# A change to a kernel

A Trainium2 kernel in raw Bass. Each change is traced through the code before it is run; then its result is given, and at the end why.

## The inputs

From the reference program:

~~~python
kernel_name = 'mk_early_fusion_d1_tok_img1024_r4_aae693'
~~~

The reference program's inputs, by name, type and shape:

~~~text
x: float32 [64, 3, 96, 96]
txt: float32 [64, 77, 256]
L0_tok_W: float32 [256, 768]
L0_tok_b: float32 [256]
L0_tok_cls_token: float32 [1, 1, 256]
L0_tok_pos_enc: float32 [1, 37, 256]
L0_attn_W_in: float32 [256, 1024]
L0_attn_conv_w: float32 [512, 4]
L0_attn_conv_b: float32 [512]
L0_attn_W_x: float32 [512, 48]
L0_attn_W_dt: float32 [16, 512]
L0_attn_b_dt: float32 [512]
L0_attn_A_log: float32 [512, 16]
L0_attn_D: float32 [512]
L0_attn_W_out: float32 [512, 256]
L0_ffn_index_b: int32 [512]
L0_ffn_index_t: int32 [512]
L0_ffn_sw1: float32 [128, 256]
L0_ffn_sb1: float32 [128]
L0_ffn_sw2: float32 [128, 256]
L0_ffn_sb2: float32 [128]
L0_ffn_sw3: float32 [256, 128]
L0_ffn_sb3: float32 [256]
L0_ffn_s_ln_g: float32 [128]
L0_ffn_s_ln_b: float32 [128]
L0_ffn_sg_w: float32 [1, 256]
L0_ffn_sg_b: float32 [1]
L0_ffn_eg_w: float32 [8, 256]
L0_ffn_eg_b: float32 [8]
L0_ffn_exp_bias: float32 [8]
L0_ffn_ew1: float32 [8, 128, 256]
L0_ffn_eb1: float32 [8, 128]
L0_ffn_ew2: float32 [8, 128, 256]
L0_ffn_eb2: float32 [8, 128]
L0_ffn_ew3: float32 [8, 256, 128]
L0_ffn_eb3: float32 [8, 256]
L0_ffn_sel_ln_g: float32 [128]
L0_ffn_sel_ln_b: float32 [128]
~~~

## The kernel

This version passes the check below. Parts that the changes do not touch are left out, as marked.

~~~python
from contextlib import ExitStack
import concourse.bass as bass
from concourse import mybir
ALU = mybir.AluOpType
ACT = mybir.ActivationFunctionType
AX = mybir.AxisListType
F32 = mybir.dt.float32
I32 = mybir.dt.int32
P = 128
EPS = 1e-5
BIG = 1e30
A_TOP = -1e-26
ON_POOL = (1, 4, 6, 9, 13)
def fusion_kernel(nc, x_patches, txt_t, tok_w, tok_b, cls_t, pos_t, w_in, conv_w, conv_b, w_x, w_dt, b_dt,
# ... lines 15 to 17 left out
    SEQ = 2
    IMG = IMG2 // SEQ
    TXT = txt_t.shape[-1]
    T = 1 + IMG + TXT
    TOK = SEQ * T
    DM = out.shape[2]
    DC = DM // P
    DI = d_skip.shape[0] * d_skip.shape[1]
    CH = DI // P
    NQ = 4
    DQ = P // NQ
    J = P // DQ
    NI = a_log.shape[3]
    NS = NQ * NI
    UNITS = CH * NI
    UNIT = J * TOK
    TAPS = conv_w.shape[2]
    PAD = TAPS - 1
    R = w_dt.shape[0]
    H = sw3.shape[0]
    BATCH = GROUPS * SEQ
    ROWS = BATCH * T
    XRING, SLOTS, HRING = 8, 2, 4
# ... lines 41 to 43 left out
    E = gate_w.shape[2] - 1
# ... lines 45 to 47 left out
    u_scratch = nc.dram_tensor("u_scratch", (2, J, DQ, 2 * TOK), F32, kind="Internal").ap()
    delta_scratch = nc.dram_tensor("delta_scratch", (2, J, DQ, 2 * TOK), F32, kind="Internal").ap()
    h2_scratch = nc.dram_tensor("h2_scratch", (ROWS, DM), F32, kind="Internal").ap()
    h2_groups = h2_scratch.rearrange("(g s t) d -> g t s d", s=SEQ, t=T)
    out_groups = out.rearrange("(g s) t d -> g t s d", s=SEQ)
    out_rows = out.rearrange("b t d -> (b t) d")
    with ExitStack() as whole:
        def sem(name):
            return whole.enter_context(nc.semaphore(name))
        def sb_in(stack, name, shape, dt=F32):
            return stack.enter_context(nc.sbuf_tensor(name, shape, dt))
        psum = whole.enter_context(nc.psum_tensor("psum", [P, 8, 512], F32))
# ... lines 60 to 70 left out
        with ExitStack() as ctx:
            def sb(name, shape, dt=F32):
                return sb_in(ctx, name, shape, dt)
# ... lines 74 to 86 left out
            skip_w = sb("skip_w", [P, CH, P])
            wout = sb("wout", [P, CH, DM])
            w12 = sb("w12", [P, DC, 2 * H])
            b12 = sb("b12", [P, 2 * H])
            w3 = sb("w3", [P, DM])
            b3 = sb("b3", [P, DM])
            lng = sb("lng", [P, 1])
            lnb = sb("lnb", [P, 1])
# ... lines 95 to 101 stand in the diff
            xh = sb("xh", [P, 2, DC, TOK])
            sq = sb("sq", [P, DC, TOK])
            lnv = sb("lnv", [P, TOK])
            eps = sb("eps", [P, SEQ])
# ... lines 106 to 109 left out
            xs = sb("xs", [P, 2, CH, TOK])
            sz = sb("sz", [P, 2, CH, TOK])
            dbl = sb("dbl", [64, TOK])
            delta = sb("delta", [P, CH, TOK])
# ... lines 114 to 127 stand in the diff
            gate = sb("gate", [P, SEQ, H])
            vv = sb("vv", [P, SEQ, H])
            st3 = sb("st3", [P, SEQ, 6])
            mv3 = sb("mv3", [P, SEQ, 2])
# ... lines 132 to 140 stand in the diff
            flat = psum[:].rearrange("p b t -> p (b t)")
            YB, AB, BB, CB = 4, 5, 6, 7
# ... lines 143 to 149 stand in the diff
            h2_ps = psum[0:T, AB, 0:SEQ * DM].rearrange("p (s d) -> p s d", s=SEQ)
            f12_ps = psum[0:T, AB, 0:SEQ * 2 * H].rearrange("p (s d) -> p s d", s=SEQ)
            vt_ps = psum[:, AB, 0:TOK].rearrange("p (s t) -> p s t", s=SEQ)
# ... lines 153 to 159 stand in the diff
                return pair((CB, BB)[half])
            def dt_bank(half):
                return pair((AB, BB)[half])
            const_in = sem("const_in")
            const_pool = sem("const_pool")
            const_dve = sem("const_dve")
# ... lines 166 to 176 stand in the diff
            lnv_done = sem("lnv_done")
# ... lines 178 to 188 left out
            dbl_ev = sem("dbl_ev")
# ... lines 190 to 206 stand in the diff
            c_dve = sem("c_dve")
            c_pool = sem("c_pool")
            red_mm = sem("red_mm")
            y_done = sem("y_done")
# ... lines 211 to 220 stand in the diff
            f12_mm = sem("f12_mm")
            h2n_done = sem("h2n_done")
            th_done = sem("th_done")
            gate_done = sem("gate_done")
            v_done = sem("v_done")
            st3_done = sem("st3_done")
# ... lines 227 to 232 stand in the diff
            o_done = sem("o_done")
            out_out = sem("out_out")
            const_loads = [
# ... lines 236 to 238 left out
                (w12[:, :, 0:H], sw1), (w12[:, :, H:2 * H], sw2), (w3[:], sw3),
                (b12[:, 0:H], sb1.partition_broadcast(P)), (b12[:, H:2 * H], sb2.partition_broadcast(P)),
# ... lines 241 to 247 stand in the diff
                    e.wait_ge(semaphore, value)
            def runs(g):
                return not isinstance(g, int) or 0 <= g < GROUPS
# ... lines 251 to 264 left out
            with nc.Block() as block:
                @block.sync
                def _(sp):
                    def load_patches(g):
                        sp.dma_start(xp[:], x_patches[g]).then_inc(xp_in, 16)
# ... lines 270 to 283 stand in the diff
                            sp.dma_start(buf[q * DQ:(q + 1) * DQ, p].rearrange("p n t -> p (n t)"),
                                         rows.partition_broadcast(DQ)).then_inc(done, 16)
                    def body(i, r):
                        p = (r + 1) % 2
                        if runs(i + 3):
                            sp.wait_ge(tok_mm, i + 3)
                            load_patches(i + 3)
                        if runs(i + 1):
                            sp.wait_ge(dbl_ev, i + 2)
# ... lines 293 to 328 stand in the diff
                @block.tensor
                def _(pe):
                    def project(p, bank, at):
                        for c in range(2):
                            for k in range(DC):
                                mm = pe.matmul(bank[:, c], win[:, k, at + c * P:at + (c + 1) * P], xh[:, p, k],
                                               start=(k == 0), stop=(k == DC - 1))
                        return mm
                    def tokens(g):
                        pe.wait_ge(xp_in, 16 * (g + 1))
                        need(pe, xs_done, 2 * g)
                        for c in range(DC):
                            for k in range(FK):
# ... lines 342 to 353 stand in the diff
                            mm = pe.matmul(var_ps, mean_w[:], sq[:, k], start=(k == 0), stop=(k == DC - 1))
                        mm.then_inc(var_mm, 1)
# ... lines 356 to 391 left out
                    def proj_delta(g):
# ... lines 393 to 399 left out
                        for half in range(2):
                            for c in range(2):
                                mm = pe.matmul(dt_bank(half)[:, c], wdt[32:33 + R, (2 * half + c) * P:(2 * half + c + 1) * P],
                                               dbl[32:33 + R, :], start=True, stop=True)
# ... lines 404 to 421 stand in the diff
                            pe.wait_ge(o_done, g - 1)
                        for s in range(SEQ):
# ... lines 424 to 426 left out
                            for c in range(CH):
                                mm = pe.matmul(h2_ps[:, s], y[:, r % 2, c, s * T:(s + 1) * T], wout[:, c],
# ... lines 429 to 442 left out
                    def ffn_in(g):
# ... lines 444 to 448 left out
                        for s in range(SEQ):
                            for k in range(DC):
                                pe.matmul(f12_ps[:, s], x2t[:, k, s], w12[:, k], start=(k == 0), stop=False)
# ... lines 452 to 465 stand in the diff
                        for k in range(UNITS):
# ... lines 467 to 469 left out
                                tokens(i + 2)
# ... lines 471 to 479 stand in the diff
                                var(i + 2)
                            if k == 7 and runs(i - 1):
                                out_proj(i - 1, (r - 1) % HRING)
# ... lines 483 to 494 left out
                            if k == 14 and runs(i + 2):
# ... lines 496 to 520 stand in the diff
                            need(act, scan_done, v - SLOTS + 1)
# ... lines 522 to 533 stand in the diff
                        act.wait_ge(lnv_done, g + 1)
                        nc.scalar.activation(rstd_ps, lnv[:], ACT.Exp, scale=-0.5).then_inc(rstd_done, 1)
# ... lines 536 to 554 left out
                    def softplus_exp(g):
                        act.wait_ge(abs_done, 2 * g + 2)
                        nc.scalar.activation(soft[:], soft[:], ACT.Exp, scale=-1.0).then_inc(spe_done, 1)
# ... lines 558 to 575 stand in the diff
                        nc.scalar.activation(x2t[:], x2t_ps, ACT.Copy).then_inc(x2t_ev, 1)
# ... lines 577 to 582 stand in the diff
                    def body(i, r):
                        p = r % 2
                        for k in range(UNITS):
                            if runs(i):
                                exps(i, p, k)
                            if k == 1 and runs(i + 1):
# ... lines 589 to 600 stand in the diff
                                act.preload_act_table_set("natural_log_exp_and_others")
                            if k == 7 and runs(i + 1):
                                softplus_exp(i + 1)
                                softplus_ln(i + 1)
# ... lines 605 to 611 stand in the diff
                                x_out(i + 2, 0)
                            if k == 13 and runs(i + 2):
                                x_out(i + 2, 1)
                            if k == 13 and runs(i - 2):
# ... lines 616 to 623 stand in the diff
                    nc.scalar.activation(a_neg[:], a_neg[:], ACT.Exp).then_inc(const_act, 1)
# ... lines 625 to 630 stand in the diff
                    def scan(i, k):
                        v = UNITS * i + k
                        dve.wait_ge(exp_done, v + 1)
# ... lines 634 to 637 left out
                    def times_c(i, p, k):
                        if k in ON_POOL:
                            return
                        if k == ON_DVE[0]:
                            dve.wait_ge(c_in, 16 * NQ * (i + 1))
                        dve.wait_ge(scan_done, UNITS * i + k + 1)
# ... lines 644 to 663 stand in the diff
                        nc.vector.tensor_tensor(xh[:, p], xh[:, p], rstd_ps.unsqueeze(1).to_broadcast([P, DC, TOK]),
                                                ALU.mult).then_inc(xh_done, 1)
# ... lines 666 to 670 left out
                    def z_silu(g, p, half):
                        dve.wait_ge(zt_done, 2 * g + 1 + half)
                        nc.vector.scalar_tensor_tensor(out=sz[:, p, 2 * half:2 * half + 2], in0=z_tanh[:], scalar=1.0,
                                                       in1=pair(BB), op0=ALU.add, op1=ALU.mult).then_inc(sz_done, 1)
# ... lines 675 to 693 stand in the diff
                        ins.then_inc(mv2_done, 1)
# ... lines 695 to 702 left out
                    def ln3_stats(g):
                        dve.wait_ge(v_done, g + 1)
                        for s in range(SEQ):
                            ins = nc.vector.bn_stats(st3[0:T, s], vv[0:T, s])
                        ins.then_inc(st3_done, 1)
                    def ln3_ready(g):
                        dve.wait_ge(st3_done, g + 1)
                        need(dve, ve3_done, g)
                    def ln3_moments(g):
# ... lines 712 to 739 stand in the diff
                                image_tokens(i + 2, (r + 2) % HRING)
# ... lines 741 to 748 left out
                            if k == 15 and runs(i + 1):
# ... lines 750 to 768 stand in the diff
                        count[0] += 1
                        ins.then_inc(idx_step, 1)
# ... lines 771 to 787 left out
                    def const(ins):
                        done[0] += 1
                        ins.then_inc(const_dve, 1)
# ... lines 791 to 798 left out
                    for k in range(DC):
                        const(nc.vector.tensor_tensor(
                            h0[:, :, k].rearrange("p a (s t) -> p a s t", s=SEQ)[:, :, :, 0],
                            cls[:, k:k + 1].unsqueeze(2).to_broadcast([P, HRING, SEQ]),
                            pos[:, k, 0:1].unsqueeze(2).to_broadcast([P, HRING, SEQ]), ALU.add))
                    dve.wait_ge(const_act, 1)
                    const(nc.vector.tensor_scalar(a_neg[:], a_neg[:], -1.0, A_TOP, ALU.mult, ALU.min))
# ... lines 806 to 813 stand in the diff
                        dve.wait_ge(const_dve, done[0])
                        const(nc.vector.tensor_tensor(fold[:], fold[:], ident[:, q * DQ:(q + 1) * DQ], ALU.add))
# ... lines 816 to 822 left out
                    nc.vector.tensor_copy(w12[:], psum[:, 0, 0:2 * DM].rearrange("p (k h) -> p k h", k=DC)).then_inc(const_ev, 1)
# ... lines 824 to 829 stand in the diff
                    def dbu(i, p, k):
# ... lines 831 to 839 stand in the diff
                        if k == ON_POOL[0]:
                            pool.wait_ge(c_in, 16 * NQ * (i + 1))
                        pool.wait_ge(scan_done, UNITS * i + k + 1)
                        nc.gpsimd.tensor_tensor(xr[:, k % XRING], xr[:, k % XRING],
                                                cbc[:, p, k % NI].unsqueeze(1).to_broadcast([P, J, TOK]),
                                                ALU.mult).then_inc(c_pool, 1)
# ... lines 846 to 872 stand in the diff
                        q = 1 - p
                        for k in range(UNITS):
                            if runs(i) and k in ON_POOL:
                                times_c(i, p, k)
                            if k + LEAD < UNITS:
                                if runs(i):
# ... lines 879 to 902 stand in the diff
                    over_steps(pool, body)
        with ExitStack() as ctx:
            def sb(name, shape, dt=F32):
                return sb_in(ctx, name, shape, dt)
# ... lines 907 to 1216 left out
def kernel(**inputs):
# ... lines 1218 to 1224 left out
    B, C, HW, _ = a["x"].shape
    PATCH, SEQ = 16, 2
    S = HW // PATCH
    G = B // SEQ
    DM = a["tok_W"].shape[0]
    R = a["attn_W_dt"].shape[0]
    E, H, _ = a["ffn_ew1"].shape
# ... lines 1232 to 1257 left out
    T = 1 + S * S + a["txt"].shape[1]
# ... lines 1259 to 1262 left out
~~~

## The check

Each version is built for the chip and then run in the instruction-level simulator with its race detector on. The run must end, and the outputs must be finite and agree with the reference within bounds. A version can fail by a data race, a semaphore race, a deadlock, NaN or inf, wrong values, a read of memory that it has not written, or a refusal by the build. The simulator fills memory that was never written with NaN and refuses most reads of bytes that still belong to an earlier tile.

## Change 1, to the kernel above

~~~diff
--- before.py
+++ after.py
@@ -95,7 +95,8 @@
             ident = sb("ident", [P, P])
             fold = sb("fold", [P, DQ])
             mean_w = sb("mean_w", [P, P])
-            half_big = sb("half_big", [P, 2 * SEQ])
+            cent_d = sb("cent_d", [P, P])
+            neg_mean = sb("neg_mean", [P, P])
             neg_half = sb("neg_half", [P, SEQ])
             xp = sb("xp", [P, FK, IMG2])
             h0 = sb("h0", [P, HRING, DC, TOK])
@@ -114,14 +115,15 @@
             u = sb("u", [P, CH, TOK])
             bbc = sb("bbc", [P, 2, NI, TOK])
             cbc = sb("cbc", [P, 2, NI, TOK])
-            delta4 = sb("delta4", [P, 2, 2, J, 2, TOK])
-            u4 = sb("u4", [P, 2, 2, J, 2, TOK])
+            delta4 = sb("delta4", [P, 2, J, 2, TOK])
+            u4 = sb("u4", [P, 2, J, 2, TOK])
             xr = sb("xr", [P, XRING, J, TOK])
             y = sb("y", [P, 2, CH, TOK])
-            h2 = sb("h2", [P, SEQ, DM])
+            h2 = sb("h2", [P, 2, SEQ, DM])
+            plus = sb("plus", [P, T])
             st2 = sb("st2", [P, SEQ, 6])
             mv2 = sb("mv2", [P, SEQ, 2])
-            ve2 = sb("ve2", [P, SEQ])
+            lv2 = sb("lv2", [P, SEQ])
             rs2 = sb("rs2", [P, SEQ])
             x2t = sb("x2t", [P, DC, SEQ, T])
             h2n = sb("h2n", [P, SEQ, DM])
@@ -132,9 +134,7 @@
             ve3 = sb("ve3", [P, SEQ])
             rs3 = sb("rs3", [P, SEQ])
             vt = sb("vt", [P, SEQ, T])
-            ob = sb("ob", [P, 2, SEQ, DM])
-            cent_d = xr[:, 0, 0, 0:P]
-            neg_mean = xr[:, 0, 1, 0:P]
+            ob = sb("ob", [P, SEQ, DM])
             cent_h = xr[:, 0, 2, 0:P]
             lnb_row = xr[:, 0, 3, 0:P]
             gw3 = xr[:, 1].rearrange("p j t -> p (j t)")[:, 0:DM]
@@ -143,7 +143,6 @@
             def slot(k):
                 lo = (k % SLOTS) * 1024
                 return flat[:, lo:lo + UNIT]
-            y_ps = psum[:, YB, 0:TOK]
             def pair(bank):
                 return psum[:, bank, 0:2 * TOK].rearrange("p (c t) -> p c t", c=2)
             f3_ps = psum[0:T, AB, 0:SEQ * DM].rearrange("p (s d) -> p s d", s=SEQ)
@@ -153,7 +152,6 @@
             dbl_ps = psum[0:2 * NS + R, BB, 0:TOK]
             x2t_ps = psum[:, BB, 0:DC * TOK].rearrange("p (c s t) -> p c s t", c=DC, s=SEQ)
             tok_ps = psum[:, CB, 0:DC * IMG2].rearrange("p (c t) -> p c t", c=DC)
-            mean_ps = psum[:, CB, 0:TOK]
             var_ps = psum[:, CB, 0:TOK]
             rstd_ps = psum[:, CB, TOK:2 * TOK]
             def x_bank(half):
@@ -166,11 +164,12 @@
             const_act = sem("const_act")
             const_pe = sem("const_pe")
             const_ev = sem("const_ev")
+            bias_in = sem("bias_in")
             xp_in = sem("xp_in")
             txt_in = sem("txt_in")
             tok_mm = sem("tok_mm")
             img_done = sem("img_done")
-            mean_mm = sem("mean_mm")
+            cent_mm = sem("cent_mm")
             cent_done = sem("cent_done")
             sq_done = sem("sq_done")
             var_mm = sem("var_mm")
@@ -190,17 +189,16 @@
             bc_out = sem("bc_out")
             b_in = sem("b_in")
             c_in = sem("c_in")
-            delta_in = sem("delta_in")
-            u_in = sem("u_in")
+            delta_in = (sem("delta_in_lo"), sem("delta_in_hi"))
+            u_in = (sem("u_in_lo"), sem("u_in_hi"))
             dt_mm = sem("dt_mm")
             abs_done = sem("abs_done")
             spe_done = sem("spe_done")
             spl_done = sem("spl_done")
             delta_done = sem("delta_done")
-            u_out_s = sem("u_out_s")
-            delta_out_s = sem("delta_out_s")
+            u_out_s = (sem("u_out_lo"), sem("u_out_hi"))
+            delta_out_s = (sem("delta_out_lo"), sem("delta_out_hi"))
             u_done = sem("u_done")
-            mark_done = sem("mark_done")
             exp_done = sem("exp_done")
             dbu_done = sem("dbu_done")
             scan_done = sem("scan_done")
@@ -211,10 +209,9 @@
             h2_mm = sem("h2_mm")
             h2_ev = sem("h2_ev")
             h2_out = sem("h2_out")
-            h2b_done = sem("h2b_done")
             st2_done = sem("st2_done")
             mv2_done = sem("mv2_done")
-            ve2_done = sem("ve2_done")
+            lv2_done = sem("lv2_done")
             rs2_done = sem("rs2_done")
             x2t_mm = sem("x2t_mm")
             x2t_ev = sem("x2t_ev")
@@ -227,6 +224,7 @@
             mv3_done = sem("mv3_done")
             ve3_done = sem("ve3_done")
             rs3_done = sem("rs3_done")
+            vs_done = sem("vs_done")
             vt_mm = sem("vt_mm")
             vt_ev = sem("vt_ev")
             f3_mm = sem("f3_mm")
@@ -241,7 +239,7 @@
                 (b3[:], sb3.partition_broadcast(P)), (lng[:], s_ln_g), (lnb[:], s_ln_b),
             ]
             CONST_IN = 16 * len(const_loads)
-            CONST_POOL = 7
+            CONST_POOL = 9
             CONST_DVE = 14 + 2 * DC + CH * (2 + TAPS)
             def need(e, semaphore, value):
                 if not isinstance(value, int) or value > 0:
@@ -270,14 +268,27 @@
                     def load_text(g, r):
                         for s in range(SEQ):
                             sp.dma_start(h0[:, r, :, s * T + 1 + IMG:(s + 1) * T], txt_t[g, :, :, s]).then_inc(txt_in, 16)
-                    def keep(src, scratch, done):
-                        sp.dma_start(scratch.rearrange("h j d x -> (j d) h x"),
-                                     src[:].rearrange("p (h c) t -> p h (c t)", h=2)).then_inc(done, 16)
-                    def spread(scratch, dst, done):
+                    def keep_u(half):
+                        rows = u_scratch[half].rearrange("j d x -> (j d) x")
+                        sp.dma_start(rows, u[:, 2 * half:2 * half + 2].rearrange("p c t -> p (c t)")).then_inc(u_out_s[half], 16)
+                    def delta_rows(half):
+                        return delta_scratch[half].rearrange("j d (z t) -> (j d) z t", t=T)
+                    def keep_delta(half):
+                        sp.dma_start(delta_rows(half)[:, :, 1:],
+                                     delta[:, 2 * half:2 * half + 2].rearrange("p c (s t) -> p (c s) t", s=SEQ)[:, :, 1:]
+                                     ).then_inc(delta_out_s[half], 16)
+                    def spread(scratch, dst, half, done):
+                        rows = scratch[half].rearrange("j d x -> d j x")
                         for q in range(NQ):
-                            for half in range(2):
-                                sp.dma_start(dst[q * DQ:(q + 1) * DQ, half].rearrange("p j c t -> p j (c t)"),
-                                             scratch[half].rearrange("j d x -> d j x")).then_inc(done, 16)
+                            sp.dma_start(dst[q * DQ:(q + 1) * DQ, half].rearrange("p j c t -> p j (c t)"),
+                                         rows).then_inc(done[half], 16)
+                    def spread_half(g, half):
+                        need(sp, dbu_done, UNITS * (g - 1) + UNITS // 2 * (half + 1))
+                        need(sp, exp_done, UNITS * (g - 1) + UNITS // 2 * (half + 1))
+                        sp.wait_ge(u_out_s[half], 16 * (g + 1))
+                        spread(u_scratch, u4, half, u_in)
+                        sp.wait_ge(delta_out_s[half], 16 * (g + 2))
+                        spread(delta_scratch, delta4, half, delta_in)
                     def rows_out(buf, p, lo, done):
                         for q in range(NQ):
                             rows = bc_scratch[p, lo + q * NI:lo + (q + 1) * NI].rearrange("n t -> (n t)")
@@ -293,36 +304,39 @@
                             sp.dma_start(bc_scratch[p], dbl[0:2 * NS, :]).then_inc(bc_out, 16)
                         if runs(i - 3):
                             sp.wait_ge(o_done, i - 2)
-                            sp.dma_start(out_groups[i - 3], ob[0:T, p]).then_inc(out_out, 16)
+                            sp.dma_start(out_groups[i - 3], ob[0:T]).then_inc(out_out, 16)
                         if runs(i + 1):
                             need(sp, red_mm, UNITS * i)
                         if runs(i + 3):
                             need(sp, h2_mm, i)
-                            sp.wait_ge(mean_mm, i + 3)
+                            sp.wait_ge(cent_mm, i + 3)
                             load_text(i + 3, (r + 3) % HRING)
                         if runs(i + 1):
                             sp.wait_ge(bc_out, 16 * (i + 2))
                             rows_out(bbc, p, 0, b_in)
                             rows_out(cbc, p, NS, c_in)
-                            sp.wait_ge(u_done, 2 * i + 4)
-                            keep(u, u_scratch, u_out_s)
-                            sp.wait_ge(mark_done, 2 * i + 4)
-                            keep(delta, delta_scratch, delta_out_s)
-                            sp.wait_ge(u_out_s, 16 * (i + 2))
-                            spread(u_scratch, u4[:, p], u_in)
-                            sp.wait_ge(delta_out_s, 16 * (i + 2))
-                            spread(delta_scratch, delta4[:, p], delta_in)
-                        if runs(i - 3):
-                            sp.wait_ge(out_out, 16 * (i - 2))
+                            for half in range(2):
+                                sp.wait_ge(delta_done, 2 * i + 3 + half)
+                                keep_delta(half)
+                            for half in range(2):
+                                sp.wait_ge(u_done, 2 * i + 3 + half)
+                                keep_u(half)
+                            spread_half(i + 1, 0)
                         if runs(i - 1):
                             sp.wait_ge(h2_ev, i)
-                            sp.dma_start(h2_groups[i - 1], h2[0:T]).then_inc(h2_out, 16)
+                            sp.dma_start(h2_groups[i - 1], h2[0:T, p]).then_inc(h2_out, 16)
+                        if runs(i + 1):
+                            spread_half(i + 1, 1)
                     sp.dma_start(raw[:, 0], index_b).then_inc(idx_in, 16)
                     sp.dma_start(raw[:, 1], index_t).then_inc(idx_in, 16)
                     for dst, src in const_loads:
                         sp.dma_start(dst, src).then_inc(const_in, 16)
                     load_patches(0)
                     load_text(0, 0)
+                    sp.wait_ge(const_pool, CONST_POOL)
+                    for half in range(2):
+                        sp.dma_start(delta_scratch[half].rearrange("j d x -> (j d) x"),
+                                     delta[:, 2 * half:2 * half + 2].rearrange("p c t -> p (c t)")).then_inc(delta_out_s[half], 16)
                     over_steps(sp, body)
                     sp.wait_ge(h2_out, 16 * GROUPS)
                     sp.wait_ge(out_out, 16 * GROUPS)
@@ -342,12 +356,14 @@
                                 mm = pe.matmul(tok_ps[:, c], tokw[:, k, c * P:(c + 1) * P], xp[:, k],
                                                start=(k == 0), stop=(k == FK - 1))
                         mm.then_inc(tok_mm, 1)
-                    def mean(g, r):
+                    def center(g, r):
                         pe.wait_ge(img_done, g + 1)
                         pe.wait_ge(txt_in, 16 * SEQ * (g + 1))
-                        for k in range(DC):
-                            mm = pe.matmul(mean_ps, mean_w[:], h0[:, r, k], start=(k == 0), stop=(k == DC - 1))
-                        mm.then_inc(mean_mm, 1)
+                        for c in range(DC):
+                            for k in range(DC):
+                                mm = pe.matmul(pair(CB)[:, c], (cent_d if c == k else neg_mean)[:], h0[:, r, k],
+                                               start=(k == 0), stop=(k == DC - 1))
+                        mm.then_inc(cent_mm, 1)
                     def var(g):
                         pe.wait_ge(sq_done, g + 1)
                         for k in range(DC):
@@ -404,18 +420,18 @@
                             mm.then_inc(dt_mm, 1)
                     def reduce_states(i, r, k):
                         c, n = k // NI, k % NI
+                        y_ps = pair(YB)[:, c % 2]
+                        if k % (2 * NI) == 0:
+                            need(pe, y_done, CH // 2 * i + c // 2)
                         if n == 0:
-                            need(pe, y_done, CH * i + c)
-                            for j in range(J):
-                                pe.matmul(y_ps[j * DQ:(j + 1) * DQ], skip_w[:, c, j * DQ:(j + 1) * DQ], xs[:, r % 2, c],
-                                          start=True, stop=False)
+                            pe.matmul(y_ps, skip_w[:, c], xs[:, r % 2, c], start=True, stop=False)
                         product_done(pe, i, k)
                         for j in range(J):
                             mm = pe.matmul(y_ps[j * DQ:(j + 1) * DQ], fold[:], xr[:, k % XRING, j],
                                            start=False, stop=(n == NI - 1))
                         mm.then_inc(red_mm, 1)
                     def out_proj(g, r):
-                        pe.wait_ge(y_done, CH * (g + 1))
+                        pe.wait_ge(y_done, CH // 2 * (g + 1))
                         if runs(g + 2):
                             pe.wait_ge(delta_done, 2 * g + 5)
                         else:
@@ -452,14 +468,15 @@
                             mm = pe.matmul(f12_ps[:, s], ones[0:1, 0:T], b12[0:1], start=False, stop=True)
                         mm.then_inc(f12_mm, 1)
                     def v_turn(g):
-                        pe.wait_ge(v_done, g + 1)
+                        pe.wait_ge(vs_done, g + 1)
                         for s in range(SEQ):
                             mm = pe.transpose(vt_ps[:, s], vv[0:T, s], ident[0:T, 0:T])
                         mm.then_inc(vt_mm, 1)
-                    def ffn_out(g):
+                    def ffn_out(g, p):
                         pe.wait_ge(vt_ev, g + 1)
                         for s in range(SEQ):
-                            mm = pe.matmul(f3_ps[:, s], vt[:, s], w3[:], start=True, stop=True)
+                            pe.matmul(f3_ps[:, s], plus[0:T + 1], h2[0:T + 1, p, s], start=True, stop=False)
+                            mm = pe.matmul(f3_ps[:, s], vt[:, s], w3[:], start=False, stop=True)
                         mm.then_inc(f3_mm, 1)
                     def body(i, r):
                         p = r % 2
@@ -471,9 +488,11 @@
                             if k == 1 and runs(i + 1):
                                 proj_bcdt(i + 1, 1 - p)
                             if k == 1 and runs(i + 2):
-                                mean(i + 2, (r + 2) % HRING)
+                                center(i + 2, (r + 2) % HRING)
+                            if k == 0 and runs(i - 3):
+                                v_turn(i - 3)
                             if k == 1 and runs(i - 3):
-                                ffn_out(i - 3)
+                                ffn_out(i - 3, 1 - p)
                             if k == 3 and runs(i + 1):
                                 proj_delta(i + 1)
                             if k == 7 and runs(i + 2):
@@ -496,25 +515,26 @@
                                 convolve(i + 2, 1)
                             if k == 15 and runs(i + 1):
                                 proj_z(i + 1, 1 - p, 1)
-                            if k == 13 and runs(i - 2):
-                                v_turn(i - 2)
                     pe.wait_ge(const_in, CONST_IN)
                     pe.wait_ge(const_pool, CONST_POOL)
                     pe.wait_ge(const_dve, CONST_DVE)
                     for o in range(DC):
                         for k in range(DC):
-                            pe.matmul(psum[:, 0, o * 2 * H:(o + 1) * 2 * H], (cent_d if o == k else neg_mean), w12[:, k],
+                            pe.matmul(psum[:, 0, o * 2 * H:(o + 1) * 2 * H], (cent_d if o == k else neg_mean)[:], w12[:, k],
                                       start=(k == 0), stop=(k == DC - 1))
                     pe.matmul(psum[:, 1, 0:DM], cent_h, gw3, start=True, stop=True)
                     pe.matmul(psum[:, 1, DM:2 * DM], lnb_row, w3[:], start=True, stop=True).then_inc(const_pe, 1)
                     pe.wait_ge(const_ev, 3)
+                    pe.wait_ge(bias_in, 16 * 2 * SEQ)
                     over_steps(pe, body)
                 @block.scalar
                 def _(act):
                     def exps(i, p, k):
                         c, n, v = k // NI, k % NI, UNITS * i + k
                         if k == 0:
-                            act.wait_ge(delta_in, 32 * NQ * (i + 1))
+                            act.wait_ge(delta_in[0], 16 * NQ * (i + 1))
+                        if k == UNITS // 2:
+                            act.wait_ge(delta_in[1], 16 * NQ * (i + 1))
                         back = (k - SLOTS) % UNITS
                         step = i if k >= SLOTS else i - 1
                         if back in ON_POOL:
@@ -522,12 +542,14 @@
                         else:
                             need(act, c_dve, N_DVE * step + ON_DVE.index(back) + 1)
                         for j in range(J):
-                            ins = nc.scalar.activation(slot(k)[:, j * TOK:(j + 1) * TOK], delta4[:, p, c // 2, j, c % 2], ACT.Exp,
+                            ins = nc.scalar.activation(slot(k)[:, j * TOK:(j + 1) * TOK], delta4[:, c // 2, j, c % 2], ACT.Exp,
                                                        scale=a_neg[:, c, j, n:n + 1])
                         ins.then_inc(exp_done, 1)
-                    def square(g, p):
-                        act.wait_ge(cent_done, g + 1)
-                        nc.scalar.activation(sq[:], xh[:, p], ACT.Square).then_inc(sq_done, 1)
+                    def center_out(g, p):
+                        act.wait_ge(cent_mm, g + 1)
+                        nc.scalar.activation(xh[:, p], pair(CB), ACT.Copy).then_inc(cent_done, 1)
+                    def square(g):
+                        nc.scalar.activation(sq[:], pair(CB), ACT.Square).then_inc(sq_done, 1)
                     def rstd_out(g):
                         act.wait_ge(var_mm, g + 1)
                         nc.scalar.activation(lnv[:], var_ps, ACT.Ln, bias=eps[:, 0:1]).then_inc(lnv_done, 1)
@@ -558,18 +580,21 @@
                     def softplus_ln(g):
                         act.wait_ge(spe_done, g + 1)
                         nc.scalar.activation(soft[:], soft[:], ACT.Ln, bias=1.0).then_inc(spl_done, 1)
-                    def h2_copy(g):
+                    def h2_copy(g, p):
                         act.wait_ge(h2_mm, g + 1)
                         need(act, h2_out, 16 * g)
-                        need(act, h2b_done, g)
-                        need(act, h2n_done, g)
-                        need(act, st2_done, g)
-                        nc.scalar.activation(h2[0:T], h2_ps, ACT.Copy).then_inc(h2_ev, 1)
-                    def h2_scale(g):
+                        need(act, f3_mm, g - 1)
+                        nc.scalar.activation(h2[0:T, p], h2_ps, ACT.Copy).then_inc(h2_ev, 1)
+                    def ln2_rstd(g):
+                        act.wait_ge(mv2_done, g + 1)
+                        nc.scalar.activation(lv2[0:T], mv2[0:T, :, 1], ACT.Ln, bias=eps[0:T, 0:1]).then_inc(lv2_done, 1)
+                        act.wait_ge(lv2_done, g + 1)
+                        nc.scalar.activation(rs2[0:T], lv2[0:T], ACT.Exp, scale=-0.5).then_inc(rs2_done, 1)
+                    def h2_scale(g, p):
                         act.wait_ge(rs2_done, g + 1)
                         need(act, x2t_mm, g)
                         for s in range(SEQ):
-                            ins = nc.scalar.activation(h2n[0:T, s], h2[0:T, s], ACT.Copy, scale=rs2[0:T, s:s + 1])
+                            ins = nc.scalar.activation(h2n[0:T, s], h2[0:T, p, s], ACT.Copy, scale=rs2[0:T, s:s + 1])
                         ins.then_inc(h2n_done, 1)
                     def x2t_copy(g):
                         act.wait_ge(x2t_mm, g + 1)
@@ -577,6 +602,15 @@
                     def ffn_tanh(g):
                         act.wait_ge(f12_mm, g + 1)
                         nc.scalar.activation(gate[0:T], f12_ps[:, :, 0:H], ACT.Tanh, scale=0.5).then_inc(th_done, 1)
+                    def v_scale(g):
+                        act.wait_ge(rs3_done, g + 1)
+                        for s in range(SEQ):
+                            ins = nc.scalar.activation(vv[0:T, s], vv[0:T, s], ACT.Copy, scale=rs3[0:T, s:s + 1])
+                        ins.then_inc(vs_done, 1)
+                    def out_copy(g):
+                        act.wait_ge(f3_mm, g + 1)
+                        need(act, out_out, 16 * g)
+                        nc.scalar.activation(ob[0:T], f3_ps, ACT.Copy).then_inc(o_done, 1)
                     def vt_copy(g):
                         act.wait_ge(vt_mm, g + 1)
                         nc.scalar.activation(vt[:], vt_ps, ACT.Copy).then_inc(vt_ev, 1)
@@ -589,12 +623,18 @@
                                 x_gate(i + 1, 1)
                             if k == 2 and runs(i):
                                 z_gate(i, 1)
+                            if k == 1 and runs(i - 3):
+                                vt_copy(i - 3)
                             if k == 3 and runs(i - 3):
-                                vt_copy(i - 3)
+                                out_copy(i - 3)
+                            if k == 0 and runs(i - 3):
+                                v_scale(i - 3)
                             if k == 4 and runs(i + 1):
                                 dbl_copy(i + 1)
-                            if k == 6 and runs(i + 2):
-                                square(i + 2, p)
+                            if k == 4 and runs(i + 2):
+                                center_out(i + 2, p)
+                            if k == 5 and runs(i + 2):
+                                square(i + 2)
                             if k == 6 and runs(i + 1):
                                 softplus_abs(i + 1)
                             if k == 5:
@@ -605,7 +645,7 @@
                             if k == 9 and runs(i + 2):
                                 rstd_out(i + 2)
                             if k == 12 and runs(i - 1):
-                                h2_copy(i - 1)
+                                h2_copy(i - 1, 1 - p)
                             if k == 11 and runs(i - 2):
                                 x2t_copy(i - 2)
                             if k == 12 and runs(i + 2):
@@ -616,8 +656,10 @@
                                 ffn_tanh(i - 2)
                             if k == 14 and runs(i + 2):
                                 x_gate(i + 2, 0)
+                            if k == 13 and runs(i - 1):
+                                ln2_rstd(i - 1)
                             if k == 14 and runs(i - 1):
-                                h2_scale(i - 1)
+                                h2_scale(i - 1, 1 - p)
                             if k == 15 and runs(i + 1):
                                 z_gate(i + 1, 0)
                     act.wait_ge(const_in, CONST_IN)
@@ -625,6 +667,9 @@
                     act.wait_ge(const_pool, CONST_POOL)
                     act.wait_ge(const_dve, CONST_DVE)
                     act.wait_ge(const_ev, 3)
+                    for half in range(2):
+                        for s in range(SEQ):
+                            act.dma_start(h2[T:T + 1, half, s], b3[0:1]).then_inc(bias_in, 16)
                     over_steps(act, body)
                 @block.vector
                 def _(dve):
@@ -644,20 +689,17 @@
                         nc.vector.tensor_tensor(xr[:, k % XRING], slot(k).rearrange("p (j t) -> p j t", j=J),
                                                 cbc[:, p, k % NI].unsqueeze(1).to_broadcast([P, J, TOK]),
                                                 ALU.mult).then_inc(c_dve, 1)
-                    def y_out(g, p, c):
-                        dve.wait_ge(red_mm, UNITS * g + NI * (c + 1))
+                    def y_out(g, p, half):
+                        dve.wait_ge(red_mm, UNITS * g + 2 * NI * (half + 1))
                         need(dve, h2_mm, g - 1)
-                        nc.vector.tensor_tensor(y[:, p, c], y_ps, sz[:, p, c], ALU.mult).then_inc(y_done, 1)
+                        nc.vector.tensor_tensor(y[:, p, 2 * half:2 * half + 2], pair(YB), sz[:, p, 2 * half:2 * half + 2],
+                                                ALU.mult).then_inc(y_done, 1)
                     def image_tokens(g, r):
                         dve.wait_ge(tok_mm, g + 1)
                         nc.vector.tensor_tensor(
                             h0[:, r].rearrange("p c (s t) -> p c s t", s=SEQ)[:, :, :, 1:1 + IMG],
                             tok_ps.rearrange("p c (s t) -> p c s t", s=SEQ),
                             pos[:, :, 1:].unsqueeze(2).to_broadcast([P, DC, SEQ, IMG]), ALU.add).then_inc(img_done, 1)
-                    def center(g, r):
-                        dve.wait_ge(mean_mm, g + 1)
-                        nc.vector.tensor_tensor(xh[:, r % 2], h0[:, r], mean_ps.unsqueeze(1).to_broadcast([P, DC, TOK]),
-                                                ALU.subtract).then_inc(cent_done, 1)
                     def normalize(g, p):
                         dve.wait_ge(rstd_done, g + 1)
                         dve.wait_ge(cent_done, g + 1)
@@ -675,19 +717,19 @@
                     def delta_out(g):
                         dve.wait_ge(spl_done, g + 1)
                         for half in range(2):
-                            need(dve, mark_done, 2 * g)
-                            need(dve, delta_in, 32 * NQ * g)
+                            need(dve, u_done, 2 * g)
+                            need(dve, delta_in[half], 16 * NQ * g)
                             nc.vector.scalar_tensor_tensor(out=delta[:, 2 * half:2 * half + 2], in0=dt_bank(half), scalar=0.0,
                                                            in1=soft[:, 2 * half:2 * half + 2], op0=ALU.max,
                                                            op1=ALU.add).then_inc(delta_done, 1)
-                    def ln2_stats(g):
+                    def ln2_stats(g, p):
                         dve.wait_ge(h2_ev, g + 1)
                         for s in range(SEQ):
-                            ins = nc.vector.bn_stats(st2[0:T, s], h2[0:T, s])
+                            ins = nc.vector.bn_stats(st2[0:T, s], h2[0:T, p, s])
                         ins.then_inc(st2_done, 1)
                     def ln2_ready(g):
                         dve.wait_ge(st2_done, g + 1)
-                        need(dve, ve2_done, g)
+                        need(dve, lv2_done, g)
                     def ln2_moments(g):
                         for s in range(SEQ):
                             ins = nc.vector.bn_aggr(mv2[0:T, s], st2[0:T, s])
@@ -712,28 +754,20 @@
                         for s in range(SEQ):
                             ins = nc.vector.bn_aggr(mv3[0:T, s], st3[0:T, s])
                         ins.then_inc(mv3_done, 1)
-                    def ffn_residual(g, p):
-                        dve.wait_ge(f3_mm, g + 1)
-                        dve.wait_ge(h2b_done, g + 1)
-                        dve.wait_ge(rs3_done, g + 1)
-                        for s in range(SEQ):
-                            ins = nc.vector.scalar_tensor_tensor(out=ob[0:T, p, s], in0=f3_ps[:, s], scalar=rs3[0:T, s:s + 1],
-                                                                 in1=ob[0:T, p, s], op0=ALU.mult, op1=ALU.add)
-                        ins.then_inc(o_done, 1)
                     def body(i, r):
                         p = r % 2
                         q = 1 - p
                         for k in range(UNITS):
-                            if k == 2 and runs(i - 3):
-                                ln3_ready(i - 3)
+                            if k == 15 and runs(i - 2):
+                                ln3_ready(i - 2)
                             if k == 12 and runs(i - 1):
                                 ln2_ready(i - 1)
                             if runs(i):
                                 scan(i, k)
                             if k == 0 and runs(i - 1):
-                                y_out(i - 1, q, CH - 1)
-                            if runs(i) and k % NI == 0 and k > 0:
-                                y_out(i, p, k // NI - 1)
+                                y_out(i - 1, q, 1)
+                            if k == 8 and runs(i):
+                                y_out(i, p, 0)
                             if k == 1 and runs(i + 1):
                                 x_silu(i + 1, q, 1)
                             if k == 3 and runs(i + 2):
@@ -750,19 +784,15 @@
                                 z_silu(i + 1, q, 0)
                             if runs(i):
                                 times_c(i, p, k)
-                            if k == 2 and runs(i - 3):
-                                ln3_moments(i - 3)
-                            if k == 4 and runs(i + 2):
-                                center(i + 2, (r + 2) % HRING)
-                            if k == 4 and runs(i - 3):
-                                ffn_residual(i - 3, q)
+                            if k == 15 and runs(i - 2):
+                                ln3_moments(i - 2)
                             if k == 11 and runs(i - 1):
-                                ln2_stats(i - 1)
+                                ln2_stats(i - 1, q)
                             if k == 12 and runs(i - 1):
                                 ln2_moments(i - 1)
                             if k == 13 and runs(i - 2):
                                 ffn_gate(i - 2)
-                            if k == 14 and runs(i - 2):
+                            if k == 13 and runs(i - 2):
                                 ln3_stats(i - 2)
                     count = [0]
                     def index(ins):
@@ -806,8 +836,8 @@
                     const(nc.vector.tensor_scalar(gw3, w3[:], lng[:, 0:1], None, ALU.mult))
                     const(nc.vector.tensor_copy(lnb_row, lnb[:, 0:1].to_broadcast([P, P])))
                     dve.wait_ge(const_pool, CONST_POOL)
-                    const(nc.vector.tensor_tensor(cent_d, ident[:], mean_w[:], ALU.subtract))
-                    const(nc.vector.tensor_scalar(neg_mean, mean_w[:], -1.0, None, ALU.mult))
+                    const(nc.vector.tensor_tensor(cent_d[:], ident[:], mean_w[:], ALU.subtract))
+                    const(nc.vector.tensor_scalar(neg_mean[:], mean_w[:], -1.0, None, ALU.mult))
                     const(nc.vector.tensor_scalar(cent_h, ident[:], -1.0 / H, None, ALU.add))
                     const(nc.vector.tensor_tensor(fold[:], ident[:, 0:DQ], ident[:, DQ:2 * DQ], ALU.add))
                     for q in range(2, NQ):
@@ -824,6 +854,8 @@
                     nc.vector.tensor_copy(w3[:], psum[:, 1, 0:DM]).then_inc(const_ev, 1)
                     nc.vector.tensor_tensor(b3[:], psum[:, 1, DM:2 * DM], b3[:], ALU.add).then_inc(const_ev, 1)
                     dve.wait_ge(const_ev, 3)
+                    for half in range(2):
+                        dve.wait_ge(delta_out_s[half], 16)
                     over_steps(dve, body)
                 @block.gpsimd
                 def _(pool):
@@ -831,9 +863,11 @@
                         c, n, v = k // NI, k % NI, UNITS * i + k
                         if k == 0:
                             pool.wait_ge(b_in, 16 * NQ * (i + 1))
-                            pool.wait_ge(u_in, 32 * NQ * (i + 1))
+                            pool.wait_ge(u_in[0], 16 * NQ * (i + 1))
+                        if k == UNITS // 2:
+                            pool.wait_ge(u_in[1], 16 * NQ * (i + 1))
                         need(pool, red_mm, v - XRING + 1)
-                        nc.gpsimd.tensor_tensor(xr[:, k % XRING], u4[:, p, c // 2, :, c % 2],
+                        nc.gpsimd.tensor_tensor(xr[:, k % XRING], u4[:, c // 2, :, c % 2],
                                                 bbc[:, p, n].unsqueeze(1).to_broadcast([P, J, TOK]),
                                                 ALU.mult).then_inc(dbu_done, 1)
                     def times_c(i, p, k):
@@ -846,27 +880,13 @@
                     def u_out(g, p, half):
                         lo, hi = 2 * half, 2 * half + 2
                         pool.wait_ge(delta_done, 2 * g + 1 + half)
-                        need(pool, u_in, 32 * NQ * g)
+                        need(pool, u_in[half], 16 * NQ * g)
                         nc.gpsimd.tensor_tensor(u[:, lo:hi], delta[:, lo:hi], xs[:, p, lo:hi], ALU.mult).then_inc(u_done, 1)
-                        pool.wait_ge(u_done, 2 * g + 1 + half)
-                        nc.gpsimd.tensor_tensor(delta[:, lo:hi].rearrange("p c (s t) -> p (c s) t", s=SEQ)[:, :, 0],
-                                                half_big[:], half_big[:], ALU.add).then_inc(mark_done, 1)
-                    def ln2_pow(g):
-                        pool.wait_ge(mv2_done, g + 1)
-                        nc.gpsimd.tensor_tensor(ve2[0:T], mv2[0:T, :, 1], eps[0:T], ALU.add).then_inc(ve2_done, 1)
-                        pool.wait_ge(ve2_done, g + 1)
-                        need(pool, h2n_done, g)
-                        nc.gpsimd.tensor_tensor(rs2[0:T], ve2[0:T], neg_half[0:T, 0:SEQ], ALU.pow).then_inc(rs2_done, 1)
-                    def residual_bias(g, p):
-                        pool.wait_ge(h2_ev, g + 1)
-                        need(pool, out_out, 16 * (g - 1))
-                        nc.gpsimd.tensor_tensor(ob[0:T, p], h2[0:T], b3[0:T].unsqueeze(1).to_broadcast([T, SEQ, DM]),
-                                                ALU.add).then_inc(h2b_done, 1)
                     def ln3_pow(g):
                         pool.wait_ge(mv3_done, g + 1)
                         nc.gpsimd.tensor_tensor(ve3[0:T], mv3[0:T, :, 1], eps[0:T], ALU.add).then_inc(ve3_done, 1)
                         pool.wait_ge(ve3_done, g + 1)
-                        need(pool, o_done, g)
+                        need(pool, vs_done, g)
                         nc.gpsimd.tensor_tensor(rs3[0:T], ve3[0:T], neg_half[0:T, 0:SEQ], ALU.pow).then_inc(rs3_done, 1)
                     def body(i, r):
                         p = r % 2
@@ -879,24 +899,23 @@
                                     dbu(i, p, k + LEAD)
                             elif runs(i + 1):
                                 dbu(i + 1, q, k + LEAD - UNITS)
-                            if k == 2 and runs(i - 3):
-                                ln3_pow(i - 3)
+                            if k == 15 and runs(i - 2):
+                                ln3_pow(i - 2)
                             if k == 7 and runs(i + 1):
                                 u_out(i + 1, q, 0)
                                 u_out(i + 1, q, 1)
-                            if k == 11 and runs(i - 1):
-                                residual_bias(i - 1, q)
-                            if k == 12 and runs(i - 1):
-                                ln2_pow(i - 1)
                     nc.gpsimd.memset(ident[:], 0.0).then_inc(const_pool, 1)
                     nc.gpsimd.memset(mean_w[:], 1.0 / DM).then_inc(const_pool, 1)
                     nc.gpsimd.memset(neg_half[:], -0.5).then_inc(const_pool, 1)
-                    nc.gpsimd.memset(half_big[:], 0.5 * BIG).then_inc(const_pool, 1)
+                    nc.gpsimd.memset(delta[:], BIG).then_inc(const_pool, 1)
+                    nc.gpsimd.memset(plus[:], 1.0).then_inc(const_pool, 1)
                     nc.gpsimd.memset(xi[:], 0.0).then_inc(const_pool, 1)
                     nc.gpsimd.memset(eps[:], EPS).then_inc(const_pool, 1)
-                    pool.wait_ge(const_pool, 6)
+                    pool.wait_ge(const_pool, 7)
                     nc.gpsimd.affine_select(out=ident[:], in_=ident[:], compare_op=ALU.not_equal, fill=1.0, base=0,
                                             pattern=[[-1, P]], channel_multiplier=1).then_inc(const_pool, 1)
+                    pool.wait_ge(const_pool, 8)
+                    nc.gpsimd.tensor_copy(plus[0:T], ident[0:T, 0:T]).then_inc(const_pool, 1)
                     pool.wait_ge(const_in, CONST_IN)
                     pool.wait_ge(const_dve, CONST_DVE)
                     pool.wait_ge(const_ev, 3)
~~~

### Trace

1. The diff in order.
- Tiles: `cent_d`, `neg_mean` own tiles; `half_big` gone; `delta4`, `u4`, `ob` single; `h2` double; `plus`, `lv2` new.
- PSUM: `y_ps` becomes halves of `pair(YB)`; `mean_ps` goes; `center` fills `pair(CB)`.
- Semaphores: `bias_in`, `cent_mm`, `lv2_done`, `vs_done` new; `delta_in`, `u_in`, `u_out_s`, `delta_out_s` per half; `mark_done`, `h2b_done`, `ve2_done` gone; `CONST_POOL` 9.
- SP: `keep_u`, `keep_delta`, `spread_half`, initial BIG write.
- PE: `center`, one skip matmul, `v_turn` at k=0 of the next step, residual through `plus`.
- ACT: `center_out`, `square`, `ln2_rstd`, `v_scale`, `out_copy`, bias DMAs.
- DVE: `y_out` by half, LN3 work moved. Pool: mark, `ln2_pow` and `residual_bias` removed, `ln3_pow` moved.

2. Sizes: the two-column banks and `ON_POOL` indices give CH=4, NI=4, UNITS=16, DC=2. UNIT = 8T must fit 1024, so T ≤ 128. `plus[0:T + 1]` needs T < 128; `kernel` gives T = 1 + S*S + text. SBUF falls: `delta4` and `u4` each lose half, far more than the added tiles.

3. Pool constants: ident, mean_w, neg_half, delta, plus, xi, eps make 7; `wait_ge(const_pool, 7)`; affine_select 8; wait 8; `plus` copy 9. This matches 9, and the copy over `plus[0:T]` follows its memset. Row T stays 1.0. Closed.

4. Is the BIG scratch ordered? SP waits const_pool 9, then writes both halves, `delta_out_s[half]` = 16. DVE waits 16 per half before its steps, so `delta_out(0)` cannot overwrite `delta` early. `keep_delta(0)` waits `delta_done`, which follows that DVE wait, so the two DRAM writes are ordered. It writes `[:, :, 1:]` of four blocks of T; t=0 keeps 1e30. Group g ends at 16(g+2), the value `spread_half` waits. Exp of at most -1e-26 times 1e30 = -1e4 is 0, finite.

5. Single `u4`, `delta4`: `spread_half(g, 0)` waits dbu_done and exp_done 16(g-1)+8, `half 1` 16g. Units 0..7 use c//2=0, 8..15 use 1. For g=0 the values are -8 and 0, skipped; for g=1, 8 and 16. Each half gets four DMAs, 64 per group; readers wait 64(i+1) at k=0 and k=8. Pool reaches unit 8 only after the u_in[1] wait. All readers of the old bytes are done.

6. Scratch reuse: `delta_out(g)` waits delta_in[half] 64g and u_done 2g, so the earlier keep, spread and u product are over. `u_out(g)` waits u_in[half] 64g. The DMA page of the Trainium skill says two in-flight DMAs sharing a semaphore can mix counts; here the four of one half are always awaited in full before that half's next four can be issued. Closed.

7. Can SP stall? Body i waits half 0 at 16i+8, then h2_ev i (ACT k=12), then 16i+16. The next step's first need is `delta_in[0]`, already issued; unit 8 needs half 1, which depends only on step i. No cycle.

8. YB: c=0 starts column half 0, c=1 starts half 1. The PSUM page of the Trainium skill says a first_mm clears bits over the bank, not data; c=0 is finished by then. PE waits y_done 2i at k=0 and 2i+1 at k=8; `y_out(i,p,0)` waits red_mm 16i+8 and runs before DVE `times_c(8)`. Last half waits 16(i+1) in the next step's k=0. `out_proj` waits 2(g+1). No reader overlaps a writer.

9. CB: `center` waits img_done, so tok_ps has been read. c==k uses I-1/DM, else -1/DM: h0 minus mean. `center_out` waits cent_mm; `square` follows on ACT in queue order from the same PSUM; `var` waits sq_done before writing CB. `xh[:, p]` was last read by PE projections, which complete before cent_mm. `sq` was read by var(g-1), awaited in `rstd_out`. Closed.

10. `h2` parity: h2_copy(i-1) uses 1-p, SP uses (r+1)%2, the same; ffn_out(i-3) also 1-p. `need(act, f3_mm, g - 1)` frees group g-2's buffer; its store is covered by h2_out 16g. Row T: four ACT DMAs after const_ev 3 read finished b3; PE waits 64. `plus` transposed times `h2[0:T + 1]` yields h2+b3; start=True, then the vt product adds. Legal fp32 shapes if T<128.

11. LN2 on ACT: lv2 and rs2 each have a wait between write and read. mv2 reuse waits lv2_done g. rs2(g) overwrites after x2t_copy(g-1) at k=11, whose x2t_mm implies h2n_done(g-1). DVE k=12 moments depend on exps(12), not on ACT past ln2_rstd at k=13.

12. LN3 chain: gate and stats k=13, moments k=15, pow k=15, v_scale k=0 next step, v_turn k=0, vt_copy k=1, ffn_out k=1, out_copy k=3. rs3 reuse waits vs_done g. Overwriting `vv` in ffn_gate lies behind th_done, and ACT passed vt_mm at k=1 before that tanh. st3, ve3 reuse follow the same chain.

13. Does ACT k=1 or k=3 close a cycle? vt_copy needs PE k=0: possibly tokens(i+2), which wants xs_done 2(i+2), from x_silu(i+1,1), DVE k=1, from x_gate at ACT k=1, printed before vt_copy. out_copy at k=3 needs PE k=1: center wants image_tokens, DVE k=3, which needs exps(3), issued first in ACT k=3, and z_gate, k=2. No cycle in printed lines.

14. AB: v_turn(i-3) follows vs_done, hence f12 was read; ffn_out waits vt_ev. proj_delta must wait for f3's evacuation; its guard is in lines 393 to 399, left out. o_done keeps its meaning and count, and out_proj's `else` branch waits o_done g-1. ob reuse waits out_out 16g; its store waits o_done.

15. Forecast: nothing printed breaks. The riskiest new access is the single `delta4`/`u4` overwrite, closed by the dbu_done and exp_done waits in `spread_half`; next is ACT's k=3 wait, closed by exps preceding it. Remaining doubt lies in unseen lines around AB and in T. A pass is expected.

Verdict before the run: it passes the check (chance of passing: 82 in 100).

### Result

The version passed the check.

## Why change 1 passed

A near version deadlocked:

~~~text
DeadlockException: Deadlock detected!
simulate(): machine quiescent with 46 timeline(s) still parked — deadlock:
  core 0 I-1537: parked on SemWait { wait: SyncWait { sync_type: semaphore, id: 150, ant_name: Some("c_dve"), wait_mode: sem_ge_imm, wait_value: Some(33), wait_reg: None }, receive_overhead_ns: 29 }
  core 0 I-3947: parked on SemWait { wait: SyncWait { sync_type: semaphore, id: 171, ant_name: Some("rs3_done"), wait_mode: sem_ge_imm, wait_value: Some(1), wait_reg: None }, receive_overhead_ns: 8 }
[cut]
~~~

From that version to this one:

~~~diff
--- before.py
+++ after.py
@@ -628,6 +628,6 @@
                             if k == 3 and runs(i - 3):
                                 out_copy(i - 3)
-                            if k == 15 and runs(i - 2):
-                                v_scale(i - 2)
+                            if k == 0 and runs(i - 3):
+                                v_scale(i - 3)
                             if k == 4 and runs(i + 1):
                                 dbl_copy(i + 1)
~~~

The easiest place to break is where ACT waits for the LN3 scale. `v_scale` waits `rs3_done`, which Pool's `ln3_pow(i - 2)` gives at k=15 after `mv3_done`. DVE gives that in `ln3_moments(i - 2)`, k=15, issued behind `z_silu(i + 1, q, 0)` and `times_c(i, p, k)`. `z_silu` waits `zt_done` from ACT's `z_gate(i + 1, 0)`, also at k=15.

The near version put `v_scale(i - 2)` at k=15, ahead of `z_gate(i + 1, 0)` in ACT's order. The ring is then ACT on Pool, Pool on DVE, DVE on ACT. The message fits: `rs3_done` 1 is group 0, so i=2. `c_dve` 33 is 11*2 + 10 + 1, the product of unit 15 in step 2, which stands behind `z_silu`. Its waiter is likely PE's `product_done`. Pool's and DVE's parked waits are not among the printed lines.

`if k == 0 and runs(i - 3):` with `v_scale(i - 3)` lets ACT issue `z_gate` first, so the ring cannot close. PE's `v_turn(i - 3)` and ACT's `vt_copy(i - 3)` come at k=0 and k=1 of that same step. The rule is from the code: each engine issues its own list in order, and a wait blocks everything behind it.

On a chip. No chip run of this version is shown, and a pass in the simulator leaves that open.

The trace in hindsight. The forecast was right, but the deciding risk was not tested. Step 12 lists the LN3 chain with its correct places, yet checks only buffer reuse. Step 13 looks for cycles at ACT k=1 and k=3, not at `v_scale`, whose place the near run shows to be critical. Step 15 ranks the `delta4`/`u4` overwrite and ACT's k=3 wait highest. The semaphore values in steps 3 to 8 recount correctly. Step 14 leaves the `proj_delta` guard to unprinted lines, and step 13 guesses where `tokens` stands; the pass settles these doubts for the simulator only.

To carry over. When work that waits on another engine's chain moves within an in-order unrolled body, follow that chain back through everything issued ahead of each link, and check that none of it needs an instruction standing later in the waiting engine's own order.
